# A change to a kernel

A Trainium2 kernel in raw Bass. Each change is traced through the code before it is run; then its result is given, and at the end why.

## The inputs

The reference program's inputs, by name, type and shape:

~~~text
x: float32 [16, 128, 256]
ctx_512: float32 [16, 128, 64]
L0_attn_conv_w: float32 [8192, 1, 4]
L0_attn_w_qkv: float32 [256, 8192]
L0_attn_w_z: float32 [256, 4096]
L0_attn_w_b: float32 [256, 32]
L0_attn_w_a: float32 [256, 32]
L0_attn_w_out: float32 [4096, 256]
L0_attn_dt_bias: float32 [32]
L0_attn_A_log: float32 [32]
L0_attn_norm_w: float32 [128]
L0_ffn_Wr: float32 [256, 7]
L0_ffn_br: float32 [7]
L0_ffn_gate_bias: float32 [7]
L0_ffn_Wup: float32 [7, 256, 256]
L0_ffn_bup: float32 [7, 256]
L0_ffn_Wgate: float32 [7, 256, 256]
L0_ffn_bgate: float32 [7, 256]
L0_ffn_Wdown: float32 [7, 256, 256]
L0_ffn_bdown: float32 [7, 256]
L0_ffn_Wsu: float32 [256, 256]
L0_ffn_bsu: float32 [256]
L0_ffn_Wsg: float32 [256, 256]
L0_ffn_bsg: float32 [256]
L0_ffn_Wsd: float32 [256, 256]
L0_ffn_bsd: float32 [256]
~~~

## The kernel

This version passes the check below. Parts that the changes do not touch are left out, as marked.

~~~python
import concourse.bass as bass
from concourse import mybir
from contextlib import ExitStack
B, S, H = 16, 128, 256
HV, HK = 32, 16
NSTEP = 4 * HK
LAG3, LAG4 = 8, 9
EARLY = 5
SLOTS = 9
RING = 12
NT = NSTEP + LAG4
NEG = -1.0e30
# ... lines 13 to 16 left out
Q_BUP, Q_BGT, Q_WR, Q_BR, Q_GB, Q_W8, Q_MK = 0, 16, 32, 48, 56, 64, 72
Q_ST, Q_AG, Q_RS = 96, 192, 224
Q_MX, Q_RC, Q_XO = 256, 288, 320
Q_G, Q_BG, Q_F1, Q_F2, Q_T, Q_S, Q_P = 576, 608, 640, 672, 704, 736, 768
Q_ST2, Q_AG2, Q_RS2 = 832, 844, 848
XB, UB, SB = 4096, 16384, 17408
INV_OPS = 39
SEMS = """ld_x ld_small ld_kq ld_v ld_z ld_wo0 ld_wo1 ld_rows0 ld_rows1 ld_ctx ld_c st_rows st_out
st_x ld_xb st_t st_tn ld_tt ld_ta tn
cst idn xt_ps x_raw x_hi x_lo ba_ps ab pre sp gcum gt_ps
hi_kq lo_kq hi_v lo_v hi_z lo_z wo_scaled
kq_proj kq_tap3 kq_conv kq_silu sq nq_mm nq dg nk r2 sk kq_mm kqs bp
dec dec_exp inv
# ... lines 30 to 51 stand in the diff
                yield step, b // 4 - 1, 0
            elif step in ("r2", "r3", "r4") and 5 <= b <= B + 1 and b % 4 == 1:
                yield step, b // 4 - 1, 0
            elif kind in "ugd" and b >= 5:
                yield kind, e0 + (step[1] == "b"), i
        if b >= 5 and e0 % 8 == 6:
            yield "f", e0 // 8, 0
def decoder_layer(nc, x, ctx_kv, conv_w, w_qkv, w_z, w_b, w_a, w_out, dt_bias, a_log, norm_w,
# ... lines 60 to 67 left out
    with st:
# ... lines 69 to 76 left out
        def at(t, off, dims, p0=0, pn=128):
            w = width[t.name]
            return bass.AP(t, p0 * w + off, [[w, pn]] + [list(d) for d in dims])
# ... lines 80 to 82 left out
        def ps(i, off=0, dims=((1, 512),), p0=0, pn=128):
            return at(PS[i], off, dims, p0, pn)
        sem = {k: st.enter_context(nc.semaphore("s_" + k)) for k in SEMS}
# ... lines 86 to 88 left out
        scratch = nc.dram_tensor("decay_rows", [HV, B, S], f32).ap()
# ... lines 90 to 94 left out
        TTF = sb("TTF", 8, 128)
# ... lines 96 to 99 left out
        EB = sb("EB", 2, 2, 4, 128)
# ... lines 101 to 106 left out
        X = sb("X", 32, 32)
# ... lines 108 to 112 left out
        IDN = sb("IDN", 128)
# ... lines 114 to 124 left out
        KB = sb("KB", 32, 128)
        SC = sb("SC", 32, 128)
        WT = sb("WT", 32, 128)
        full = [[1, 1024]]
        idn = at(IDN, 0, [[1, 128]])
        one = at(SM, C_ONE, [[1, 1]])
        pr8 = range(8)
        def q(off, dims, p0=0, pn=128):
            return at(A1, off, dims, p0, pn)
# ... lines 134 to 139 left out
        def y_row(b):
            return at(Y, b * 256, [[1, 256]])
# ... lines 142 to 149 left out
        with nc.Block() as block:
            @block.sync
            def _(sp):
                sp.dma_start(at(Y, 0, [[H, B], [1, H]]), x.rearrange("b s h -> s b h")).then_inc(sem["ld_x"], 16)
# ... lines 154 to 195 left out
                def load_x(j):
# ... lines 197 to 199 left out
                    sp.dma_start(at(X, 0, full), x_scr[j % 2].rearrange("c i s t -> (c i) (s t)")).then_inc(sem["ld_xb"], 16)
# ... lines 201 to 218 left out
                def load_tt(m):
# ... lines 220 to 222 left out
                    if m:
                        sp.wait_ge(sem["d_mm"], 2 * m)
# ... lines 225 to 242 left out
                for c in range(4):
                    for b4 in range(4):
                        sp.dma_start(scratch[:, 4 * c + b4, :], at(X, c * 128, [[1, 128]], 32 * b4, 32)).then_inc(sem["st_rows"], 16)
# ... lines 246 to 296 left out
                for b in range(B):
                    sp.wait_ge(sem["ln1"], 4 * b + 4)
                    sp.dma_start(out[b], y_row(b)).then_inc(sem["st_out"], 16)
                sp.wait_ge(sem["st_out"], 16 * B)
            @block.gpsimd
            def _(pool):
# ... lines 303 to 311 left out
                def scale_wo(hk):
# ... lines 313 to 316 left out
                    pool.tensor_scalar(w, w, at(SM, C_NW, [[1, 1]]), 1.0, ALU.mult, ALU.mult).then_inc(sem["wo_scaled"], 1)
                def decay(n):
                    hk, g = divmod(n, 4)
                    o = (n % 2) * 1024
                    ap3 = at(EB, o, [[512, 2], [128, 4], [1, 128]])
                    pool.wait_ge(ld_rows[n % 2], 32 * (n // 2 + 1))
                    if n == 0:
                        pool.wait_ge(sem["sp"], 12)
                    pool.tensor_tensor(ap3, ap3, at(HJ, 4 * g * 32 + 2 * hk, [[1, 2], [32, 4], [0, 128]]),
                                       ALU.add).then_inc(sem["dec"], 1)
                    ap2 = at(EB, o, [[128, 8], [1, 128]])
                    pool.wait_ge(sem["dec"], 2 * n + 1)
# ... lines 329 to 344 stand in the diff
                select(at(TRI, 0, [[1, 128]]), [[1, 128]], 0, -1, 0.0, ALU.is_ge, 4)
                pool.memset(one, 1.0).then_inc(cst, 1)
                pool.memset(at(SM, C_M2, [[1, 1]]), 1.0).then_inc(cst, 1)
                select(at(SM, C_M2, [[1, 1]]), [[0, 1]], -64, 1, 0.0, ALU.is_ge, 7)
                pool.memset(at(SM, C_PH, [[1, 4]]), 0.5).then_inc(cst, 1)
# ... lines 350 to 356 left out
                for n in range(NT):
                    m, k = n - LAG3, n - LAG4
                    vn = m + 1
                    s1, s3, sv = n < NSTEP, 0 <= m < NSTEP, 0 <= vn < NSTEP
                    if n % 4 == 3 and n + 1 < NSTEP:
                        split_lo("kq", W_KQ, n // 4 + 1)
                    if s1:
# ... lines 364 to 368 left out
                        pool.tensor_tensor(at(Q2, 0, [[1, 512]]), qh, qh, ALU.mult).then_inc(sem["sq"], 1)
# ... lines 370 to 378 left out
                    if s3 and m % 4 == 3 and m + 1 < NSTEP:
# ... lines 380 to 386 left out
                    if s3:
# ... lines 388 to 390 left out
                        pool.tensor_scalar(xs, at(SM, C_SS, [[1, 8]]), 1.0 / 128, 1.0, ALU.mult, ALU.mult).then_inc(sem["xs"], 1)
                        pool.wait_ge(sem["xs"], 2 * m + 1)
                        pool.wait_ge(sem["nq"], m + 1)
                        pool.tensor_tensor(xs2, xs2, at(SM, C_NQ + (m % RING) * 4, [[1, 4], [0, 2]]), ALU.add).then_inc(sem["xs"], 1)
# ... lines 395 to 397 left out
                        pool.tensor_tensor(szp, szp, at(SM, C_RR, [[1, 8], [0, 128]]), ALU.mult).then_inc(sem["on"], 1)
# ... lines 399 to 403 left out
                    if m == NSTEP - 2:
                        mk = q(Q_MK, [[1, 16]])
                        pool.wait_ge(sem["bp"], 2 * NSTEP)
                        pool.memset(at(EB, 8, [[9, 128]]), 1.0)
                        pool.wait_ge(sem["kq_mm"], 2 * NSTEP)
                        pool.memset(mk, 1.0).then_inc(sem["cc"], 1)
                        pool.wait_ge(sem["cc"], 1)
                        pool.affine_select(out=mk, in_=mk, compare_op=ALU.is_ge, fill=0.0, base=0, pattern=[[-8, 16]],
                                           channel_multiplier=1).then_inc(sem["cc"], 1)
# ... lines 413 to 418 stand in the diff
                    if m == NSTEP - 1:
# ... lines 420 to 429 stand in the diff
                    elif kind == "f":
                        for b in range(4 * a, 4 * a + 4):
                            rs = q(Q_RS2 + 50 + b % 4, [[1, 1]])
                            pool.wait_ge(sem["ln1"], 4 * b + 3)
                            pool.tensor_tensor(rs, rs, at(SM, C_MH, [[1, 1]]), ALU.pow).then_inc(sem["pow1"], 1)
            @block.scalar
            def _(act):
                def split_hi(name, off, j):
# ... lines 438 to 444 left out
                    act.activation(at(WH, off, [[1, 512]]), at(WR, off, [[1, 512]]), ACT.Copy).then_inc(sem["hi_" + name], 1)
                def kq_tap3(n):
# ... lines 447 to 452 left out
                    for i, tile in enumerate((HK + n // 4, n // 4)):
                        act.wait_ge(sem["kq_proj"], 2 * n + 1 + i)
                        act.activation(at(kq_buf(n), i * 512, [[1, 512]]), ps(i), ACT.Copy,
                                       scale=at(CW, tile * 4 + 3, [[1, 1]])).then_inc(sem["kq_tap3"], 1)
                def decay_exp(n):
                    act.wait_ge(sem["dec"], 2 * n + 2)
                    act.activation(at(EB, (n % 2) * 1024, full), at(EB, (n % 2) * 1024, full), ACT.Exp).then_inc(sem["dec_exp"], 1)
                def x1_T(b):
                    act.wait_ge(sem["x1_tr"], b + 1)
                    if b >= 2:
                        act.wait_ge(sem["score"], 8 * (b - 1))
                    if b == 0:
                        act.wait_ge(sem["inv"], INV_OPS * HK)
                    act.activation(at(X, (b % 2) * 256, [[1, 256]]), ps(4, 0, [[1, 256]]), ACT.Copy,
                                   scale=8.0 ** -0.5).then_inc(sem["x1_T"], 1)
                    if b >= 2:
                        act.wait_ge(sem["kb"], 2 * (b - 1))
                    act.activation(at(X, 512 + (b % 2) * 256, [[1, 256]]), ps(4, 256, [[1, 256]]), ACT.Copy).then_inc(sem["x1_T"], 1)
                for i in range(8):
                    act.wait_ge(sem["x_raw"], i + 1)
                    act.activation(at(XH, i * 512, [[1, 512]]), at(BP, i * 512, [[1, 512]]), ACT.Copy).then_inc(sem["x_hi"], 1)
# ... lines 474 to 482 left out
                act.activation(at(X, 0, full), at(TM, 0, full), ACT.Ln).then_inc(sem["pre"], 1)
                for n in range(NT):
                    m, k = n - LAG3, n - LAG4
                    vn = m + 1
                    s1, s3, s4, sv = n < NSTEP, 0 <= m < NSTEP, 0 <= k < NSTEP, 0 <= vn < NSTEP
# ... lines 488 to 500 left out
                    if s3:
                        act.wait_ge(sem["t64"], m + 1)
                        act.activation(at(TA, 0, [[64, 8], [1, 32]], 32, 32), ps(6, 256, [[1, 256]], 32, 32),
                                       ACT.Copy).then_inc(sem["t64_sb"], 1)
# ... lines 505 to 515 left out
                    if sv and vn % 4 == 0:
                        act.wait_ge(sem["inv"], INV_OPS * (vn // 4 + 1))
                        act.activation(at(TM, 0, [[1, 32], [32, 32]]), at(TI, 0, [[32, 32], [1, 32]]), ACT.Copy).then_inc(sem["tn"], 1)
# ... lines 519 to 527 left out
                    if s4:
                        for i in range(2):
                            act.wait_ge(sem["on_tr"], 2 * k + 1 + i)
                            act.wait_ge(sem["o_mm"], 2 * k + 2)
                            act.activation(at(DL, i * 512, [[1, 512]]), ps(4 + i), ACT.Copy).then_inc(sem["on_T"], 1)
                    if s1:
                        act.wait_ge(sem["r2"], n + 1)
                        for b in range(4):
                            act.wait_ge(sem["kq_mm"], 2 * n + 1 + b // 2)
                            act.activation(at(SQ, b * 256, [[1, 256]]), ps(2 + b // 2, (b % 2) * 256, [[1, 256]]), ACT.Copy,
                                           scale=at(SM, C_R2 + b, [[1, 1]])).then_inc(sem["kqs"], 1)
                    if s3:
                        if s4:
                            act.wait_ge(sem["out_mm"], 2 * k + 2)
                        for i in range(2):
                            act.wait_ge(sem["d_mm"], 2 * m + 1 + i)
                            act.activation(at(DL, i * 512, [[1, 512]]), ps(4 + i), ACT.Copy).then_inc(sem["delta"], 1)
# ... lines 545 to 549 left out
                    if sv:
                        act.wait_ge(sem["sk"], vn + 1)
                        if m >= 0:
                            act.wait_ge(sem["d_mm"], 2 * m + 2)
                        for b in range(4):
                            act.wait_ge(sem["v_tr"], 2 * vn + 1 + b // 2)
                            act.activation(at(VV, b * 256, [[1, 256]]), ps(4 + b // 2, (b % 2) * 256, [[1, 256]]), ACT.Copy,
                                           scale=at(SM, C_SK + (vn % 8) * 4 + b, [[1, 1]])).then_inc(sem["vv"], 1)
                    if s3:
# ... lines 559 to 564 left out
                                               ACT.Square, accum_out=at(SM, C_SS + pr, [[1, 1]]))
                        t.then_inc(sem["ss"], 1)
                    if m == NSTEP - 1:
                        act.wait_ge(sem["ld_ctx"], 16)
                        act.wait_ge(sem["o_mm"], 2 * (NSTEP - 7) + 2)
                        for g in range(4):
# ... lines 571 to 577 stand in the diff
                            act.wait_ge(sem["w_tr"], 8 * (a - 1) + i + 1)
                        for h in range(4):
                            t = act.activation(at(SC, i * 512 + h * 128, [[1, 128]]), ps(5 + i % 3, h * 128, [[1, 128]]),
                                               ACT.Exp, bias=q(Q_MX + 4 * i + h, [[1, 1]]))
                        t.then_inc(sem["exp"], 1)
# ... lines 583 to 592 stand in the diff
                            if a >= 2:
                                act.wait_ge(sem["up"], 16 * (a - 1))
                            act.activation(at(x2_buf(a), kt * 512, [[1, 512]]), ps(2 + kt), ACT.Copy).then_inc(sem["x2_T"], 1)
                    elif kind == "r2":
                        act.wait_ge(sem["route"], 22 * a + 19)
                        act.activation(q(Q_T, [[8, 4], [1, 7]]), q(Q_G, [[8, 4], [1, 7]]), ACT.Exp).then_inc(sem["route_exp"], 1)
                    elif kind == "r3":
# ... lines 600 to 602 left out
                        act.activation(at(U2, 0, [[1, 512]], 0, 8), ps(2, 0, [[1, 512]], 0, 8), ACT.Copy).then_inc(sem["p_T"], 1)
# ... lines 604 to 618 left out
            def _(dve):
                def tap(name, n, buf, tiles, s):
                    for i, tile in enumerate(tiles):
# ... lines 622 to 626 left out
                        dve.scalar_tensor_tensor(acc, ps(i, 0, [[128, 4], [1, 128 - s]]), at(CW, tile * 4 + 3 - s, [[1, 1]]), acc,
                                                 ALU.mult, ALU.add).then_inc(sem[name + "_conv"], 1)
# ... lines 629 to 633 left out
                def inverse(j):
# ... lines 635 to 637 left out
                    dve.tensor_scalar(at(TI, 1, [[66, 16]]), at(X, 1, [[66, 16]]), -1.0, None, ALU.mult).then_inc(inv, 1)
# ... lines 639 to 642 left out
                    for s in (2, 4, 8):
                        nb, blk = 16 // s, 66 * s
                        for it in range(min(nb, s)):
# ... lines 646 to 652 left out
                            dve.tensor_tensor(at(TM, o, dims[0]), at(X, xo, dims[1]), at(TI, to, dims[2]), ALU.mult).then_inc(inv, 1)
# ... lines 654 to 660 left out
                        for it in range(min(nb, s)):
# ... lines 662 to 668 left out
                            dve.tensor_tensor(at(TM, o, dims[0]), at(TI, xo, dims[1]), at(UT, to, dims[2]), ALU.mult).then_inc(inv, 1)
# ... lines 670 to 672 left out
                        dve.tensor_reduce(at(TI, s, [[blk, nb], [1, s], [32, s]]), at(TM, 0, [[s, nb * s * s], [1, s]]),
                                          AX.X, ALU.add, negate=True).then_inc(inv, 1)
                        done += 1
                        yield 100 + nb * s * s * s
                    for q4 in range(4):
                        k0, kn = 4 * q4, 16 - 4 * q4
                        dve.wait_ge(inv, done)
                        dve.tensor_tensor(at(TM, 0, [[16 * kn, 4], [kn, 16], [1, kn]]), at(X, k0 * 32 + 16, [[0, 4], [1, 16], [32, kn]]),
                                          at(TI, k0 * 32 + k0, [[32, 4], [0, 16], [1, kn]]), ALU.mult).then_inc(inv, 1)
# ... lines 682 to 684 left out
                        dve.tensor_reduce(at(UT, k0, [[1, 4], [16, 16]]), at(TM, 0, [[kn, 64], [1, kn]]), AX.X,
                                          ALU.add).then_inc(inv, 1)
                        done += 1
                        yield 100 + 64 * kn
                    for q4 in range(4):
                        i0, kn = 4 * q4, 4 * q4 + 4
                        dve.wait_ge(inv, done)
                        dve.tensor_tensor(at(TM, 0, [[16 * kn, 4], [kn, 16], [1, kn]]),
                                          at(TI, 16 * 32 + 16 + i0, [[1, 4], [0, 16], [32, kn]]),
                                          at(UT, 0, [[0, 4], [1, 16], [16, kn]]), ALU.mult).then_inc(inv, 1)
# ... lines 695 to 697 left out
                        dve.tensor_reduce(at(TI, 16 + i0, [[1, 4], [32, 16]]), at(TM, 0, [[kn, 64], [1, kn]]), AX.X,
                                          ALU.add, negate=True).then_inc(inv, 1)
# ... lines 700 to 711 left out
                def norm_x1(g):
                    dve.wait_ge(sem["y_add"], 2 * (NSTEP - 4 + g) + 2)
# ... lines 714 to 730 left out
                def norm_rows(b, stats, aggr, rs, ln, power):
                    dve.bn_stats(q(stats, [[1, 6]]), y_row(b)).then_inc(ln, 1)
                    dve.wait_ge(ln, 4 * b + 1)
                    dve.bn_aggr(q(aggr, [[1, 2]]), q(stats, [[1, 6]])).then_inc(ln, 1)
                    dve.wait_ge(ln, 4 * b + 2)
                    dve.tensor_scalar(q(rs, [[1, 1]]), q(aggr + 1, [[1, 1]]), 1e-5, None, ALU.add).then_inc(ln, 1)
                    dve.wait_ge(power, b + 1)
                    dve.tensor_scalar(y_row(b), y_row(b), q(aggr, [[1, 1]]), q(rs, [[1, 1]]), ALU.subtract,
                                      ALU.mult).then_inc(ln, 1)
# ... lines 740 to 770 left out
                dve.reciprocal(tm, tm).then_inc(spl, 1)
                dve.wait_ge(spl, 5)
                dve.tensor_tensor(az, az, lnx, ALU.mult).then_inc(spl, 1)
                dve.wait_ge(spl, 7)
                dve.tensor_tensor(az, az, tm, ALU.mult).then_inc(spl, 1)
                dve.wait_ge(spl, 8)
                dve.scalar_tensor_tensor(at(SZ, 0, full), at(SZ, 0, full), 0.0, az, ALU.max, ALU.add).then_inc(spl, 1)
                dve.wait_ge(spl, 9)
                dve.scalar_tensor_tensor(at(TM, 0, [[32, 16], [1, 32]]), at(SZ, 32, [[64, 16], [1, 32]]), -1.0,
                                         at(SM, C_AL, [[0, 16], [1, 32]]), ALU.mult, ALU.mult).then_inc(spl, 1)
# ... lines 781 to 783 left out
                dve.scalar_tensor_tensor(at(HJ, 0, [[32, 16], [1, 32]]), at(TM, 512, [[32, 16], [1, 32]]), -1.0,
                                         at(SZ, 0, [[64, 16], [1, 32]]), ALU.mult, ALU.subtract).then_inc(spl, 1)
                dve.wait_ge(sem["gt_ps"], 1)
                dve.tensor_copy(at(X, 0, [[1, 512]]), ps(3)).then_inc(spl, 1)
                kq_tap(0, 1)
                for n in range(NT):
                    m, k = n - LAG3, n - LAG4
                    vn = m + 1
                    s1, s3, s4, sv = n < NSTEP, 0 <= m < NSTEP, 0 <= k < NSTEP, 0 <= vn < NSTEP
                    rate = 1 if s1 else 2
                    if s3:
                        dve.wait_ge(sem["u1"], m + 1)
                        for i in range(2):
                            dve.tensor_scalar(at(U1, 0, [[1, 256]], 32 + 64 * i, 32), ps(6 + i, 0, [[1, 256]], 32 + 64 * i, 32),
                                              -1.0, None, ALU.mult).then_inc(sem["u1_sb"], 1)
# ... lines 799 to 806 left out
                    if 1 <= n <= NSTEP:
                        dve.wait_ge(sem["nq_mm"], n)
                        dve.tensor_scalar(at(SM, C_NQ + ((n - 1) % RING) * 4, [[1, 4]]), ps(3, 0, [[1, 4]]), 1e-6, 128e-6, ALU.add,
                                          ALU.mult).then_inc(sem["nq"], 1)
# ... lines 811 to 828 left out
                    if s1:
                        for b in range(4):
                            if b % 2 == 0:
                                dve.wait_ge(sem["kq_mm"], 2 * n + 1 + b // 2)
                            dve.scalar_tensor_tensor(at(SQ, b * 256, [[1, 128]]), ps(2 + b // 2, (b % 2) * 256, [[1, 128]]), 1.0, idn,
                                                     ALU.mult, ALU.mult, accum_out=at(SM, C_DG + b, [[1, 1]])).then_inc(sem["dg"], 1)
# ... lines 835 to 837 left out
                        dve.tensor_scalar(at(SM, C_NK, [[1, 4]]), at(SM, C_DG, [[1, 4]]), 1e-6, None, ALU.add).then_inc(sem["nk"], 1)
# ... lines 839 to 841 left out
                        dve.reciprocal(at(SM, C_R2, [[1, 4]]), at(SM, C_NK, [[1, 4]])).then_inc(sem["r2"], 1)
# ... lines 843 to 851 left out
                    if s4:
                        for i in range(2):
                            yo = at(Y, (4 * (k % 4) + 2 * i) * 256, [[1, 512]])
                            dve.wait_ge(sem["out_mm"], 2 * k + 1 + i)
                            if k >= 4:
                                dve.wait_ge(sem["y_add"], 2 * (k - 4) + 1 + i)
                            dve.tensor_tensor(yo, yo, ps(7 - i), ALU.add).then_inc(sem["y_add"], 1)
                    if s1:
# ... lines 860 to 863 left out
                        for v in range(2):
                            dve.tensor_tensor(slot(n, v * 256, [[512, 4], [128, 2], [1, 128]]),
                                              at(SQ, 0, [[256, 4], [128, 2], [1, 128]]),
                                              at(EB, (n % 2) * 1024 + v * 512, [[128, 4], [0, 2], [1, 128]]),
                                              ALU.mult).then_inc(sem["bp"], 1)
                    pump(2000)
                    if s3:
                        dve.wait_ge(sem["z_silu"], 2 * m + 2)
                        for i in range(2):
                            dve.wait_ge(sem["o_mm"], 2 * m + 1 + i)
                            dve.tensor_tensor(z_half(m, i), z_half(m, i), ps(6 + i), ALU.mult).then_inc(sem["og"], 1)
# ... lines 875 to 888 left out
                def top(f, c):
                    dve.wait_ge(rt, c)
                    dve.tensor_reduce(q(Q_S, [[1, 4]]), r(Q_BG), AX.X, ALU.max).then_inc(rt, 1)
                    dve.wait_ge(rt, c + 1)
                    dve.tensor_tensor(r(Q_T), r(Q_BG), rb(Q_S), ALU.is_equal).then_inc(rt, 1)
                    dve.wait_ge(rt, c + 2)
                    dve.tensor_tensor(r(Q_T), r(Q_T), q(Q_W8, [[0, 4], [1, 7]]), ALU.mult).then_inc(rt, 1)
                    dve.wait_ge(rt, c + 3)
                    dve.tensor_reduce(q(Q_S, [[1, 4]]), r(Q_T), AX.X, ALU.max).then_inc(rt, 1)
                    dve.wait_ge(rt, c + 4)
# ... lines 899 to 905 stand in the diff
                            dve.wait_ge(sem["exp"], 8 * (a - 1) + i + 1)
                        dve.tensor_reduce(q(Q_MX + 4 * i, [[1, 4]]), ps(5 + i % 3, 0, [[128, 4], [1, 128]]), AX.X, ALU.max,
                                          negate=True).then_inc(sem["smax"], 1)
# ... lines 909 to 927 stand in the diff
                        dve.tensor_tensor(r(Q_G), ps(1, 0, [[8, 4], [1, 7]]), q(Q_BR, [[0, 4], [1, 7]]), ALU.add).then_inc(rt, 1)
# ... lines 929 to 935 stand in the diff
                        dve.tensor_tensor(r(Q_F1), r(Q_F1), r(Q_F2), ALU.add).then_inc(rt, 1)
                        dve.wait_ge(rt, c + 15)
                        dve.tensor_scalar(r(Q_F1), r(Q_F1), -NEG, NEG, ALU.mult, ALU.add).then_inc(rt, 1)
                        dve.wait_ge(rt, c + 16)
                        dve.tensor_tensor(r(Q_G), r(Q_G), r(Q_F1), ALU.add).then_inc(rt, 1)
                        dve.wait_ge(rt, c + 17)
                        dve.tensor_reduce(q(Q_S, [[1, 4]]), r(Q_G), AX.X, ALU.max).then_inc(rt, 1)
                        dve.wait_ge(rt, c + 18)
                        dve.tensor_tensor(r(Q_G), r(Q_G), rb(Q_S), ALU.subtract).then_inc(rt, 1)
                    elif kind == "r2":
                        c = 22 * a + 19
                        dve.wait_ge(sem["route_exp"], a + 1)
                        dve.tensor_reduce(q(Q_S, [[1, 4]]), r(Q_T), AX.X, ALU.add).then_inc(rt, 1)
                        dve.wait_ge(rt, c + 1)
                        dve.reciprocal(q(Q_S, [[1, 4]]), q(Q_S, [[1, 4]])).then_inc(rt, 1)
                        dve.wait_ge(rt, c + 2)
                        dve.tensor_tensor(r(Q_P + 32 * (a % 2)), r(Q_T), rb(Q_S), ALU.mult).then_inc(rt, 1)
                    elif kind == "r4":
                        for j in range(2):
# ... lines 955 to 957 left out
                            dve.tensor_tensor(yo, yo, ps(2 + j), ALU.add).then_inc(sem["y_bias"], 1)
                    elif kind == "g":
                        s_ap = s_buf(a, i * 512, [[1, 512]])
                        dve.wait_ge(sem["g_silu"], 2 * a + i + 1)
                        dve.tensor_tensor(s_ap, s_ap, u_buf(a, i * 512, [[1, 512]]), ALU.mult).then_inc(sem["glu"], 1)
                    elif kind == "d":
# ... lines 964 to 968 left out
                        for b in range(2):
                            yo = y_row(4 * g + 2 * i + b)
                            if e8:
                                dve.wait_ge(sem["y_exp"], 4 * (a - 1) + 2 * i + b + 1)
                            dve.scalar_tensor_tensor(yo, ps(i, b * 256, [[1, 256]]),
                                                     q(Q_P + 32 * (g % 2) + 8 * (2 * i + b) + e8, [[1, 1]]), yo, ALU.mult,
                                                     ALU.add).then_inc(sem["y_exp"], 1)
                    elif kind == "f":
                        for b in range(4 * a, 4 * a + 4):
                            dve.wait_ge(sem["y_exp"], 32 * a + 28 + b % 4 + 1)
                            norm_rows(b, Q_ST2 + 20 + 6 * (b % 4), Q_AG2 + 40 + 2 * (b % 4), Q_RS2 + 50 + b % 4, sem["ln1"], sem["pow1"])
            @block.tensor
            def _(pe):
# ... lines 982 to 1007 left out
                    pe.wait_ge(sem["sq"], n + 1)
                    pe.wait_ge(sem["kqs"], 4 * n + 4)
                    for b in range(4):
                        t = pe.matmul(ps(3, b, [[1, 1]]), at(Q2, b * 128, [[1, 128]]), one, start=True, stop=True)
                    t.then_inc(sem["nq_mm"], 1)
# ... lines 1013 to 1019 stand in the diff
                        pe.wait_ge(sem["delta"], 2 * NSTEP - 1)
                    for kt in range(2):
                        pe.transpose(ps(4, kt * 128, [[1, 128]]), at(Y, b * 256 + kt * 128, [[1, 128]]), idn)
                    if b == 0:
                        pe.wait_ge(sem["ctx_rep"], 4)
                    for hf in range(2):
                        t = pe.transpose(ps(4, 256 + hf * 128, [[1, 128]]), at(BP, b * 256 + hf * 128, [[1, 128]]), idn)
# ... lines 1027 to 1029 left out
                for kt in range(2):
                    for g in range(4):
                        for b in range(4):
                            t = pe.transpose(ps(kt * 4 + g, b * 128, [[1, 128]]), at(Y, (4 * g + b) * H + kt * 128, [[1, 128]]), idn)
# ... lines 1034 to 1036 left out
                for half in range(2):
                    for b8 in range(8):
                        for kt in range(2):
                            t = pe.matmul(ps(half, b8 * 64, [[1, 64]]), at(BP, kt * 2048 + (half * 8 + b8) * 128, [[1, 128]]),
# ... lines 1041 to 1047 left out
                for c in range(4):
                    t = pe.transpose(ps(3, c * 128, [[1, 128]]), at(TM, 512 + c * 128, [[1, 128]]), idn)
                t.then_inc(sem["gt_ps"], 1)
                pe.wait_ge(sem["sp"], 13)
                for n in range(NT):
                    m, k = n - LAG3, n - LAG4
                    vn = m + 1
                    s1, s3, s4, sv = n < NSTEP, 0 <= m < NSTEP, 0 <= k < NSTEP, 0 <= vn < NSTEP
                    if s3:
# ... lines 1057 to 1060 left out
                        for pr in pr8:
                            for i in range(2):
                                r0 = 64 * i
# ... lines 1064 to 1082 left out
                    if s3:
# ... lines 1084 to 1089 left out
                        for pr in pr8:
                            for i in range(2):
                                r0 = 32 + 64 * i
# ... lines 1093 to 1129 left out
                    if s4:
                        pe.wait_ge(sem["on"], k + 1)
                        for i in range(2):
# ... lines 1133 to 1136 left out
                            else:
                                pe.wait_ge(sem["x1_T"], 2)
# ... lines 1139 to 1143 left out
                        for i in range(2):
                            pe.wait_ge(sem["on_T"], 2 * k + 1 + i)
# ... lines 1146 to 1156 left out
                    if s3:
                        pe.wait_ge(sem["tt128_sb"], m + 1)
                        for i in range(2):
                            if s4:
                                pe.wait_ge(sem["on_T"], 2 * k + 1 + i)
# ... lines 1162 to 1164 left out
                            for j in range(4):
                                pr = 4 * i + j
                                t = pe.matmul(ps(4 + i, j * 128, [[1, 128]]), at(TTF, pr * 128, [[1, 128]]), at(VV, pr * 128, [[1, 128]]),
                                              start=True, stop=True)
                            t.then_inc(sem["d_mm"], 1)
                    if n >= EARLY:
                        kq_proj(n + 1)
                    if s3:
                        pe.wait_ge(sem["delta"], 2 * m + 2)
                        for i in range(2):
                            if s4:
                                pe.wait_ge(sem["y_add"], 2 * k + 2 - i)
# ... lines 1177 to 1183 left out
                    if sv:
                        pe.wait_ge(sem["v_silu"], vn + 1)
                        for b in range(4):
                            if b % 2 == 0 and s3:
                                pe.wait_ge(sem["delta"], 2 * m + 1 + b // 2)
                            for v in range(2):
                                t = pe.transpose(ps(4 + b // 2, (b % 2) * 256 + v * 128, [[1, 128]]), at(A2, v * 512 + b * 128, [[1, 128]]), idn)
                            if b % 2:
                                t.then_inc(sem["v_tr"], 1)
                    if m == NSTEP - 1:
                        pe.wait_ge(sem["ld_c"], 144)
                        pe.wait_ge(sem["kqs"], 4 * NSTEP)
                        for c in range(4):
                            t = pe.transpose(ps(3, c * 8, [[1, 8]]), at(TM, 256 + 128 * c, [[1, 128]], 0, 8), at(IDN, 0, [[1, 8]], 0, 8))
                        t.then_inc(sem["bias_tr"], 1)
# ... lines 1199 to 1218 stand in the diff
                        if i < 3:
                            pe.wait_ge(sem["exp"], 8 * a + (7, 8, 6)[i])
                        elif i % 2:
                            pe.wait_ge(sem["wt_dve"], 4 * a + (i - 3) // 2 + 1)
                        else:
                            pe.wait_ge(sem["wt_act"], 4 * a + (i - 4) // 2 + 1)
                        for h in range(4):
# ... lines 1226 to 1247 stand in the diff
                        pe.wait_ge(sem["ln0"], 16 * a + 16)
                        for kt in range(2):
                            pe.wait_ge(*free[2 + kt])
                            for b in range(4):
                                t = pe.transpose(ps(2 + kt, b * 128, [[1, 128]]), at(Y, (4 * a + b) * 256 + kt * 128, [[1, 128]]), idn)
                            t.then_inc(sem["x2_tr"], 1)
                            free[2 + kt] = sem["x2_T"], 2 * a + kt + 1
                    elif kind == "r1":
# ... lines 1256 to 1263 left out
                    elif kind == "r3":
                        pe.wait_ge(sem["route"], 22 * a + 22)
                        pe.wait_ge(*free[2])
                        for b in range(4):
                            t = pe.transpose(ps(2, b * 128, [[1, 128]], 0, 8), q(Q_P + 32 * (a % 2) + 8 * b, [[1, 8]]), idn)
                        t.then_inc(sem["p_tr"], 1)
                        free[2] = sem["p_T"], a + 1
                    elif kind == "r4":
# ... lines 1272 to 1325 left out
~~~

## The check

Each version is built for the chip and then run in the instruction-level simulator with its race detector on. The run must end, and the outputs must be finite and agree with the reference within bounds. A version can fail by a data race, a semaphore race, a deadlock, NaN or inf, wrong values, a read of memory that it has not written, or a refusal by the build. The simulator fills memory that was never written with NaN and refuses most reads of bytes that still belong to an earlier tile. The race detector takes semaphore waits and drains, with what follows from them, as order. Queue order serves between TensorE's matmuls and transposes, except in the row-tile case below; on another engine it does not order a compute instruction's write after an earlier compute instruction's read, whatever the distance. It also counts as data races, when nothing orders them, two engines on one PSUM bank and 32-partition quadrant, reads included; two matmuls from different row tiles of one tiling mode into one bank and quadrant; and two Pool instructions in which different Q7 cores both read or both write the same 16 partitions, the cores being counted from each operand's start partition. A wait on an engine's compute instruction covers its earlier compute instructions. Most reads of SBUF or PSUM bytes last written under another tensor's name are refused, padding included.

## Change 1, to the kernel above

~~~diff
--- before.py
+++ after.py
@@ -30,22 +30,23 @@
 ti_init zeros u1 u1_sb t64 t64_sb tt64 tt64_sb u2 u2_sb tt128 tt128_sb
 z_mm z_silu v_proj v_tap3 v_conv v_silu v_tr vv d_mm delta o_mm og ss xs rr on on_tr on_T out_mm y_add
 ln_s ln_a ln_v ln_pow x1 cc bias_tr bias_T ctx_rep x1_tr x1_T kb
-score smax exp w_tr wt_act wt_dve pv att ln0 pow0 ln1 pow1
+score smax exp w_tr wt_act wt_dve pv ot_sb o_tr att ln0 pow0 ln1 pow1
 x2_tr x2_T gate_mm route route_exp p_tr p_T bias_mm y_bias
 up u gate g_silu glu down y_exp""".split()
-MIXED = ("s0 v5 s1 v6 ua0 v7 s2 s3 r2 ua1 s4 s5 ub0 s6 s7 ub1 r0 n ga0 ga1 r3 w0 w1 gb0 gb1 r1 w2 w3 r4 da0 w4 v0 "
-         "w5 da1 v1 w6 w7 db0 v2 v3 db1 v4").split()
-def mixed_steps():
+PE_ORDER = ("s0 s1 s2 ua0 T1 ua1 s3 s4 s5 r2 ub0 ub1 r0 n s6 s7 ga0 ga1 r3 w0 w1 gb0 r1 w2 w3 gb1 r4 w4 da0 v0 w5 w6 "
+            "da1 t0 w7 db0 db1 v1").split()
+ACT_ORDER = "s0 E1 ua0 s1 ua1 s2 r2 s3 ub0 s4 ub1 s5 r0 n s6 ga0 s7 ga1 r3 w0 w1 gb0 w2 w3 gb1 w4 e0 w5 w6 w7".split()
+DVE_ORDER = "s0 s1 s2 X1 s3 s4 s5 r2 s6 s7 ga0 ga1 r1 w0 w1 gb0 w2 w3 gb1 r4 w4 da0 w5 w6 x0 da1 w7 db0 db1".split()
+POOL_ORDER = "X1 n".split()
+def mixed_steps(order):
     for b in range(B + 5):
         e0 = 2 * (b - 5)
-        for step in MIXED:
+        for step in order:
             kind, i = step[0], int(step[-1]) if step[-1].isdigit() else 0
-            if kind in "sw" and b < B:
+            if kind in "swvetx" and b < B:
                 yield kind, b, i
-            elif kind == "v":
-                j = b if i < 5 else b - 1
-                if 0 <= j < B:
-                    yield kind, j, i
+            elif kind in "VETX" and 0 <= b - 1 < B:
+                yield kind.lower(), b - 1, i
             elif kind == "n" and b + 1 < B:
                 yield kind, b + 1, 0
             elif step in ("r0", "r1") and 4 <= b <= B and b % 4 == 0:
@@ -329,16 +330,16 @@
                     pool.affine_select(out=ap2, in_=ap2, compare_op=ALU.is_ge, fill=NEG, base=0, pattern=[[0, 8], [1, 128]],
                                        channel_multiplier=-1).then_inc(sem["dec"], 1)
                 def block_keys(b):
+                    pool.wait_ge(sem["x1_T"], 2 * b + 2)
+                    if b >= 2:
+                        pool.wait_ge(sem["score"], 8 * (b - 1))
+                    elif b == 0:
+                        pool.wait_ge(sem["d_mm"], 2 * NSTEP)
+                        pool.wait_ge(sem["cc"], 5)
                     for hf in range(2):
-                        pool.wait_ge(sem["x1_T"], 2 * b + 2)
-                        if b:
-                            pool.wait_ge(sem["score"], 8 * b)
-                        else:
-                            pool.wait_ge(sem["d_mm"], 2 * NSTEP)
-                            pool.wait_ge(sem["cc"], 3)
-                        pool.tensor_tensor(at(KB, hf * 2048, [[128, 16], [1, 128]]),
-                                           at(X, 512 + (b % 2) * 256 + hf * 128, [[0, 16], [1, 128]]),
-                                           q(Q_MK, [[1, 16], [0, 128]]), ALU.mult).then_inc(sem["kb"], 1)
+                        pool.tensor_tensor(at(KB, (b % 2) * 1024 + hf * 512, [[128, 4], [1, 128]]),
+                                           at(X, 512 + (b % 2) * 256 + hf * 128, [[0, 4], [1, 128]]),
+                                           q(Q_MK, [[1, 4], [0, 128]]), ALU.mult).then_inc(sem["kb"], 1)
                 pool.memset(idn, 0.0).then_inc(cst, 1)
                 select(idn, [[-1, 128]], 0, 1, 1.0, ALU.not_equal, 2)
                 pool.memset(at(TRI, 0, [[1, 128]]), 1.0).then_inc(cst, 1)
@@ -413,6 +414,10 @@
                         pool.wait_ge(sem["cc"], 2)
                         pool.affine_select(out=mk, in_=mk, compare_op=ALU.is_ge, fill=0.0, base=7, pattern=[[8, 16]],
                                            channel_multiplier=-1).then_inc(sem["cc"], 1)
+                        for c, half in ((3, 8), (4, 4)):
+                            pool.wait_ge(sem["cc"], c)
+                            pool.tensor_tensor(q(Q_MK, [[1, half]]), q(Q_MK, [[1, half]]), q(Q_MK + half, [[1, half]]),
+                                               ALU.add).then_inc(sem["cc"], 1)
                         for j in range(7):
                             pool.memset(q(Q_W8 + j, [[1, 1]]), 8.0 - j)
                         pool.memset(q(Q_P, [[1, 64]]), 1.0).then_inc(sem["cc"], 1)
@@ -420,10 +425,10 @@
                         pool.wait_ge(sem["ld_ctx"], 16)
                         pool.tensor_copy(at(EB, 0, [[9, 128], [1, 8]]), at(TI, 0, [[8, 128], [1, 8]])).then_inc(sem["cc"], 1)
                         block_keys(0)
-                for kind, a, i in mixed_steps():
+                for kind, a, i in mixed_steps(POOL_ORDER):
                     if kind == "n":
                         block_keys(a)
-                    elif kind == "v" and i == 7:
+                    elif kind == "x":
                         pool.wait_ge(sem["ln0"], 4 * a + 3)
                         pool.tensor_tensor(q(Q_RS2, [[1, 1]]), q(Q_RS2, [[1, 1]]), at(SM, C_MH, [[1, 1]]),
                                            ALU.pow).then_inc(sem["pow0"], 1)
@@ -571,7 +576,7 @@
                             act.activation(at(BP, 8 * g, [[32, 128], [1, 8]]), at(TI, 0, [[8, 128], [1, 8]]),
                                            ACT.Copy).then_inc(sem["ctx_rep"], 1)
                         x1_T(0)
-                for kind, a, i in mixed_steps():
+                for kind, a, i in mixed_steps(ACT_ORDER):
                     if kind == "s":
                         act.wait_ge(sem["smax"], 8 * a + i + 1)
                         if a:
@@ -583,10 +588,13 @@
                     elif kind == "w" and i % 2:
                         act.wait_ge(sem["w_tr"], 8 * a + i + 1)
                         if a:
-                            act.wait_ge(sem["pv"], a)
+                            act.wait_ge(sem["pv"], 2 * (a - 1) + i // 4 + 1)
                         act.activation(at(WT, i * 512, [[1, 512]]), ps(5 + i % 3), ACT.Copy).then_inc(sem["wt_act"], 1)
                     elif kind == "n":
                         x1_T(a)
+                    elif kind == "e":
+                        act.wait_ge(sem["pv"], 2 * a + i + 1)
+                        act.activation(at(TTF, i * 512, [[1, 512]]), ps(4), ACT.Copy).then_inc(sem["ot_sb"], 1)
                     elif kind == "r0":
                         for kt in range(2):
                             act.wait_ge(sem["x2_tr"], 2 * a + kt + 1)
@@ -899,7 +907,7 @@
                     dve.tensor_tensor(r(f), r(Q_T), rb(Q_S), ALU.is_equal).then_inc(rt, 1)
                     dve.wait_ge(rt, c + 5)
                     dve.scalar_tensor_tensor(r(Q_BG), r(f), NEG, r(Q_BG), ALU.mult, ALU.add).then_inc(rt, 1)
-                for kind, a, i in mixed_steps():
+                for kind, a, i in mixed_steps(DVE_ORDER):
                     if kind == "s":
                         dve.wait_ge(sem["score"], 8 * a + i + 1)
                         if a:
@@ -909,19 +917,20 @@
                     elif kind == "w" and i % 2 == 0:
                         dve.wait_ge(sem["w_tr"], 8 * a + i + 1)
                         if a:
-                            dve.wait_ge(sem["pv"], a)
+                            dve.wait_ge(sem["pv"], 2 * (a - 1) + i // 4 + 1)
                         dve.tensor_copy(at(WT, i * 512, [[1, 512]]), ps(5 + i % 3)).then_inc(sem["wt_dve"], 1)
-                    elif kind == "v" and i == 7:
-                        att = sem["att"]
-                        dve.wait_ge(sem["pv"], a + 1)
-                        dve.reciprocal(q(Q_RC, [[1, 32]]), ps(4, 8, [[9, 32]])).then_inc(att, 1)
-                        dve.wait_ge(att, 3 * a + 1)
-                        dve.tensor_tensor(q(Q_XO, [[8, 32], [1, 8]]), ps(4, 0, [[9, 32], [1, 8]]), q(Q_RC, [[1, 32], [0, 8]]),
-                                          ALU.mult).then_inc(att, 1)
-                        dve.wait_ge(att, 3 * a + 2)
-                        dve.tensor_tensor(y_row(a), y_row(a), q(Q_XO, [[1, 256]]), ALU.add).then_inc(att, 1)
-                        dve.wait_ge(att, 3 * a + 3)
-                        norm_rows(a, Q_ST2, Q_AG2, Q_RS2, sem["ln0"], sem["pow0"])
+                    elif kind == "x":
+                        att, rc = sem["att"], Q_RC + 16 * i
+                        dve.wait_ge(sem["o_tr"], 2 * a + i + 1)
+                        dve.reciprocal(q(rc, [[4, 4], [1, 4]]), ps(4, 8, [[32, 4], [128, 4]])).then_inc(att, 1)
+                        dve.wait_ge(att, 5 * a + 2 * i + 1)
+                        dve.tensor_tensor(q(Q_XO + 128 * i, [[32, 4], [8, 4], [1, 8]]), ps(4, 0, [[32, 4], [128, 4], [1, 8]]),
+                                          q(rc, [[4, 4], [1, 4], [0, 8]]), ALU.mult).then_inc(att, 1)
+                        if i:
+                            dve.wait_ge(att, 5 * a + 4)
+                            dve.tensor_tensor(y_row(a), y_row(a), q(Q_XO, [[1, 256]]), ALU.add).then_inc(att, 1)
+                            dve.wait_ge(att, 5 * a + 5)
+                            norm_rows(a, Q_ST2, Q_AG2, Q_RS2, sem["ln0"], sem["pow0"])
                     elif kind == "r1":
                         c = 22 * a
                         dve.wait_ge(sem["gate_mm"], a + 1)
@@ -929,7 +938,7 @@
                         dve.wait_ge(rt, c + 1)
                         dve.tensor_tensor(r(Q_BG), r(Q_G), q(Q_GB, [[0, 4], [1, 7]]), ALU.add).then_inc(rt, 1)
                         if a == 0:
-                            dve.wait_ge(sem["cc"], 5)
+                            dve.wait_ge(sem["cc"], 7)
                         top(Q_F1, c + 2)
                         top(Q_F2, c + 8)
                         dve.wait_ge(rt, c + 14)
@@ -1013,7 +1022,7 @@
                 def x1_tr(b):
                     pe.wait_ge(sem["x1"], b + 1)
                     if b >= 2:
-                        pe.wait_ge(sem["att"], 3 * (b - 2) + 2)
+                        pe.wait_ge(sem["att"], 5 * (b - 2) + 4)
                     elif b:
                         pe.wait_ge(sem["on_T"], 2 * NSTEP - 1)
                     else:
@@ -1199,20 +1208,23 @@
                         x1_tr(0)
                 free = {0: (sem["v_conv"], 6 * NSTEP - 1), 1: (sem["v_conv"], 6 * NSTEP),
                         2: (sem["kqs"], 4 * NSTEP - 2), 3: (sem["bias_T"], 1)}
-                for kind, a, i in mixed_steps():
+                for kind, a, i in mixed_steps(PE_ORDER):
                     if kind == "s":
-                        pe.wait_ge(sem["kb"], 2 * a + i // 4 + 1)
-                        if i >= 3:
-                            pe.wait_ge(sem["exp"], 8 * a + i - 2)
-                        elif a and i == 0:
-                            pe.wait_ge(sem["wt_dve"], 4 * a)
-                        elif a:
-                            pe.wait_ge(sem["wt_act"], 4 * a - (i == 2))
-                        elif i == 0:
-                            pe.wait_ge(sem["on_T"], 2 * NSTEP)
-                        else:
-                            pe.wait_ge(sem["y_add"], 2 * NSTEP)
-                        pe.matmul(ps(5 + i % 3), at(X, (a % 2) * 256 + (i // 4) * 128, [[1, 128]]), at(KB, i * 512, [[1, 512]]),
+                        row = 32 * (i % 4)
+                        if i == 0:
+                            pe.wait_ge(sem["kb"], 2 * a + 2)
+                            if a:
+                                pe.wait_ge(sem["wt_dve"], 4 * a)
+                                pe.wait_ge(sem["wt_act"], 4 * a)
+                            else:
+                                pe.wait_ge(sem["on_T"], 2 * NSTEP)
+                                pe.wait_ge(sem["y_add"], 2 * NSTEP)
+                        elif i == 3:
+                            pe.wait_ge(sem["exp"], 8 * a + 3)
+                        elif i == 6:
+                            pe.wait_ge(sem["exp"], 8 * a + 5)
+                        pe.matmul(ps(5 + i % 3), at(X, (a % 2) * 256 + (i // 4) * 128, [[1, 128]], row, 32),
+                                  at(KB, (a % 2) * 1024 + (i // 4) * 512, [[1, 512]], row, 32),
                                   start=True, stop=True).then_inc(sem["score"], 1)
                     elif kind == "w":
                         pe.wait_ge(sem["exp"], 8 * a + i + 1)
@@ -1226,22 +1238,25 @@
                             t = pe.transpose(ps(5 + i % 3, h * 128, [[1, 128]]), at(SC, i * 512 + h * 128, [[1, 128]]), idn)
                         t.then_inc(sem["w_tr"], 1)
                     elif kind == "v":
-                        if i == 0:
-                            if a + 1 < B:
-                                pe.wait_ge(sem["x1_T"], 2 * (a + 1) + 2)
-                            else:
-                                pe.wait_ge(sem["att"], 3 * (a - 1) + 2)
-                            if a == 0:
-                                pe.wait_ge(sem["cc"], 5)
-                        if i % 2:
-                            pe.wait_ge(sem["wt_act"], 4 * a + i // 2 + 1)
+                        if i:
+                            pe.wait_ge(sem["att"], 5 * a + 2)
+                        elif a + 1 < B:
+                            pe.wait_ge(sem["x1_T"], 2 * (a + 1) + 2)
                         else:
-                            pe.wait_ge(sem["wt_dve"], 4 * a + i // 2 + 1)
-                        for h in range(4 * i, 4 * i + 4):
-                            t = pe.matmul(ps(4, h * 9, [[1, 9]]), at(WT, h * 128, [[1, 128]]), at(EB, a * 72 + (h // 4) * 9, [[1, 9]]),
-                                          start=True, stop=True)
-                        if i == 7:
-                            t.then_inc(sem["pv"], 1)
+                            pe.wait_ge(sem["att"], 5 * (a - 1) + 4)
+                        if a == 0 and i == 0:
+                            pe.wait_ge(sem["cc"], 7)
+                        pe.wait_ge(sem["wt_act"], 4 * a + 2 * i + 2)
+                        pe.wait_ge(sem["wt_dve"], 4 * a + 2 * i + 2)
+                        for r in range(4):
+                            t = pe.matmul(ps(4, 0, [[1, 512]], 32 * r, 32), at(EB, a * 72 + (4 * i + r) * 9, [[1, 32]]),
+                                          at(WT, (4 * i + r) * 512, [[1, 512]]), start=True, stop=True)
+                        t.then_inc(sem["pv"], 1)
+                    elif kind == "t":
+                        pe.wait_ge(sem["ot_sb"], 2 * a + i + 1)
+                        for h in range(4):
+                            t = pe.transpose(ps(4, h * 128, [[1, 128]]), at(TTF, i * 512 + h * 128, [[1, 128]]), idn)
+                        t.then_inc(sem["o_tr"], 1)
                     elif kind == "n":
                         x1_tr(a)
                     elif kind == "r0":
~~~

### Trace

1. The hunks, in order.
- SEMS gains `ot_sb` and `o_tr`. `MIXED` becomes four per-engine orders, and capital steps act on `b - 1`.
- `block_keys`: KB is two buffers of 1024 columns, with 4 mask columns and new waits.
- Pool mask: two in-place adds on `Q_MK`, so `cc` ends at 7 instead of 5.
- Pool tail: `POOL_ORDER`, and kind `x` does the pow.
- ACT: `wt_act` waits on `pv`; new step `e` copies bank 4 to TTF.
- DVE: `wt_dve` waits on `pv`; step `x` handles half of the heads from bank 4; `att` counts 5 per row; `cc` 7.
- PE: `x1_tr` waits on `att`; scores use 32-row tiles in banks 5 to 7; `v` uses four column tiles in bank 4; new transposes `t`.

2. Mask. Do the counts and values agree? memset makes `cc` 1 and the selects make 2 and 3. The loop waits 3 and adds columns 8..15 into 0..7 (4), then waits 4 and adds 4..7 into 0..3 (5). The `Q_P` memset makes 6 and the EB copy 7. `block_keys(0)` waits 5; DVE r1 and the first `v` wait 7. The original mask has 1 at (p, j) for p//8 == j, so the folded one has 1 where (p//8) % 4 == h. That is what a 32-row slice of four heads needs.

3. Score values. For i=5 the row is 32, half 1, KB columns (a%2)*1024+512. Partitions 32..63 hold local heads 4..7, so global heads are 20..23 = 4i..4i+3, as the old layout gave. Both operands start at the same partition, and row starts 0/32/64/96 are legal.

4. Score bank hazards. Different row tiles write the same bank, and queue order does not serve there.
- s0 (row 0) and s3 (row 96) share bank 5. s3 waits `exp` 8a+3, hence exps 0 to 2. s4 and s5 in banks 6 and 7 are covered by the same wait.
- s6 (bank 5) and s7 (bank 6) follow `exp` 8a+5, hence exps 3 and 4.
- Transposes w0, w1 and w2 wait `exp` 7, 8 and 6, the last scores in banks 5, 6 and 7.
- s0 of the next row waits `wt_dve` 4a and `wt_act` 4a, all eight copies. For a=0 it waits `on_T` 128 and `y_add` 128, the last readers of banks 5, 6 and 7.
Each exp follows its smax, so ACT and DVE reads of one bank are ordered too.

5. KB and X. `block_keys(2)` writes half 0 after `score` 8, all scores of row 0. `block_keys(1)` writes columns 1024..2047 behind Pool's own `d_mm` wait. `x1_T(b)` still waits `score` 8(b-1) and `kb` 2(b-1), all of row b-2. s0 waits `kb` 2a+2, and Pool waited `x1_T` 2a+2 before it, so X is landed.

6. PV operands. `at(EB, a * 72 + (4 * i + r) * 9, [[1, 32]])` reads 32 columns where 9 matter. The last is a=15, i=1, r=3: 1080+63=1143, up to 1174. EB is 2048 wide. The V copy and ones fill 0..1151. Are 1152..1174 written and finite? Slot 1 (1024..2047) was last written by `decay_exp(63)`, also under the name EB, with `Exp` of a finite value or about -1e30. Pool's `bp` 128 wait orders that before `cc` 7. The surplus output rows are finite junk.

7. PV layout. Block 4i+r uses WT (4i+r)*512 and its own V columns, and lands on partitions 32r..32r+31, 512 columns, one bank. All 128 partitions are written by the four matmuls, so `e` reads nothing stale. After the transposes, column h*128+32r+d is head 16i+4r+h. `x` reads [[32,4],[128,4],[1,8]] and writes Q_XO+128i+32r+8h+d, which is 8*head. The sum is at d=8. Reciprocals occupy 288..319, ahead of Q_XO at 320.

8. Bank 4, the most shared place, for a row a. Sequence: x1_tr(a+1), x1_T, v0, e0, t0, x0, v1, e1, t1, x1, next x1_tr.
- v0 waits `x1_T` 2a+4; for a=15 it waits `att` 74, the second multiply of row 14.
- t0 waits `ot_sb` 2a+1; v1 waits `att` 5a+2, after the multiply of half 0.
- t1 waits `ot_sb` 2a+2; x1_tr(b) waits `att` 5(b-2)+4, the multiply of half 1. In block b, T1 stands before n on PE, so that multiply is of row b-1, as x1_tr(b+1) needs.
- x1_tr(1) follows s0 of row 0, which waited `kb` 2 and so x1_T(0).
Every pair is ordered.

9. TTF and WT. e0(a) waits `pv` 2a+1, and v0(a) stands after t0 and t1 of row a-1 on PE; a wait covers earlier instructions. The loop's reads of TTF by `d_mm` are also earlier on PE. WT block i<4 is rewritten after `pv` 2(a-1)+1, others after 2(a-1)+2. v0 waits two copies from each engine, blocks 0..3; v1 waits four.

10. DVE scratch. Could x0(a) overwrite Q_XO while the add of a-1 reads it? `att` 5(a-1)+5 was waited before `norm_rows`. Q_RC is covered by the wait on 5(a-1)+4. For i=1 the multiply waits 5a+3, its reciprocal. `norm_rows` runs once per row, and POOL_ORDER gives one `x` per row, so `ln0` 4a+3 and `pow0` agree.

11. Deadlock, middle block.
- PE s3 needs ACT s2, behind ua0, E1 and ua1; their PE steps precede s3 or are in the previous block.
- ACT ub0 stands before s4; PE ub0 needs nothing from s4. PE s6 needs ACT s4, and PE ub0 is ahead of s6.
- ACT ga0 precedes s7; PE ga0 follows PE s7, which has no wait of its own. PE w1 then gets exp 8.
- PE w3 needs DVE w0, behind r1, whose PE step is ahead of w2. PE w7 needs DVE w4, behind gb1 and r4, both ahead on PE.
- PE v0 needs ACT w3 and DVE w2, earlier. t0 needs ACT e0 after w4; fine. DVE x0 needs t0, which precedes w7; v1 needs x0, ACT w7 and DVE w6.
- PE db1 may need DVE da1, behind x0 and so t0; t0 is earlier on PE.
No cycle shows in the printed waits. The expert steps' bank waits are left out in part; PE takes them through `free`, and on PE only r1 against gb1 changes order among them.

12. Ends. b=16 gives T1, E1 and X1 for row 15; r0 at b=16 waits `ln0` 64, produced by that X1 with Pool's X1. `f` on Pool stands after n, so kb of the next row is not held behind it.

13. Legality. M=32 outputs at partitions 0/32/64/96 are column tiles with matching starts. Each DVE instruction has one PSUM input. Pool touches only SBUF, from partition 0. The name `r` becomes a PE local; the PE code printed never calls `r(`, though some lines are out.

14. Forecast: a pass. The riskiest access is the second `v` group overwriting bank 4 while DVE may read the first half; `pe.wait_ge(sem["att"], 5 * a + 2)` closes it. The residual risk lies in omitted expert waits under the new orders.

Verdict before the run: it passes the check (chance of passing: 84 in 100).

### Result

The version passed the check.

## Why change 1 passed

A near version deadlocked:

~~~text
DeadlockException: Deadlock detected!
simulate(): machine quiescent with 14 timeline(s) still parked — deadlock:
  Core 0: ACT waits for DVE, DVE waits for PL, PL waits for ACT.
  Core 0: ACT is stuck at I-7802 (EventSemaphore, just before kernel.py:585): s_smax (Sem201) is 11 and must be >= 12. DVE I-14652 (TensorReduce, kernel.py:915) would add 1, but comes 2 instructions after I-14649, where DVE is stuck; 116 more instructions would add to it.
[cut]
~~~

From that version to this one:

~~~diff
--- before.py
+++ after.py
@@ -34,9 +34,9 @@
 x2_tr x2_T gate_mm route route_exp p_tr p_T bias_mm y_bias
 up u gate g_silu glu down y_exp""".split()
-PE_ORDER = ("s0 s1 s2 ua0 T1 ua1 s3 s4 s5 r2 ub0 ub1 s6 s7 ga0 r0 n ga1 r3 w0 w1 gb0 r1 w2 w3 gb1 r4 w4 da0 v0 w5 w6 "
+PE_ORDER = ("s0 s1 s2 ua0 T1 ua1 s3 s4 s5 r2 ub0 ub1 r0 n s6 s7 ga0 ga1 r3 w0 w1 gb0 r1 w2 w3 gb1 r4 w4 da0 v0 w5 w6 "
             "da1 t0 w7 db0 db1 v1").split()
-ACT_ORDER = ("s0 ua0 s1 ua1 E1 s2 r2 s3 ub0 s4 ub1 s5 n s6 ga0 s7 ga1 r0 r3 w0 w1 gb0 w2 w3 gb1 w4 e0 w5 w6 w7").split()
-DVE_ORDER = ("s0 s1 s2 X1 s3 s4 s5 r2 s6 s7 ga0 ga1 r1 w0 w1 gb0 w2 w3 gb1 r4 w4 da0 w5 w6 x0 da1 w7 db0 db1").split()
-POOL_ORDER = ("n X1").split()
+ACT_ORDER = "s0 E1 ua0 s1 ua1 s2 r2 s3 ub0 s4 ub1 s5 r0 n s6 ga0 s7 ga1 r3 w0 w1 gb0 w2 w3 gb1 w4 e0 w5 w6 w7".split()
+DVE_ORDER = "s0 s1 s2 X1 s3 s4 s5 r2 s6 s7 ga0 ga1 r1 w0 w1 gb0 w2 w3 gb1 r4 w4 da0 w5 w6 x0 da1 w7 db0 db1".split()
+POOL_ORDER = "X1 n".split()
 def mixed_steps(order):
     for b in range(B + 5):
~~~

The easiest place to break was the order of `x` and `n` across Pool, ACT and DVE. On DVE, `X1` stands between `s2` and `s3`. Its `norm_rows` holds the queue at `dve.wait_ge(power, b + 1)` until Pool runs the `pow0` instruction.

The near version had Pool at `n X1`. In block 1, `block_keys(2)` first runs `pool.wait_ge(sem["x1_T"], 2 * b + 2)`, which is 6. ACT produces that in its own `n`, after `s5`. ACT was stuck at `s_smax` 11 needing 12, which is 8·1+3+1: `s3` of row 1. The missing reduce stood on DVE behind I-14649, likely the final `tensor_scalar` of `norm_rows` for row 0. So ACT waits for DVE, DVE for Pool and Pool for ACT, as the message says.

`POOL_ORDER = "X1 n".split()` breaks the cycle. Pool's `x` needs only `ln0` 4a+3, which DVE raises before its `pow0` wait. The steps feeding DVE's `X1` are also ahead: ACT has `E1` right after `s0`, and PE has `T1` before `s3`. The rule, from the code and the message, is that each queue stops at its first unmet wait.

On a chip. No chip run of this version is shown, and a pass in the simulator leaves that open.

The trace in hindsight. The forecast was right. Steps 4 to 10 close the bank, buffer and count risks with recounted numbers. Step 11 bears on the near fault but follows only PE, ACT and DVE. It never sets Pool's `X1` against `n`, nor DVE's wait on `pow0` against ACT's `n`. Step 10 mentions Pool's `x` only as one per row, and step 12 mentions Pool only for row 15's `X1` and for `f` after `n`, so the cycle the near version hit was left unexamined. The pass settles step 11's open doubt about the omitted expert waits, for the simulator only; that part rested on left-out lines.

To carry over. When one shared step list is split into per-engine orders, trace every cross-engine wait through all queues, Pool included, and check that a short step another engine blocks on does not stand behind one that needs a later step of a third engine.
